# A change to a kernel

A Trainium2 kernel in Tile. Each change is traced through the code before it is run; then its result is given, and at the end why.

## The inputs

From the reference program:

~~~python
kernel_name = 'mk_conv_attn_hybrid_d2_conv_nhwc96_b0d37e'
~~~

The reference program's inputs, by name, type and shape:

~~~text
x: float32 [4, 64, 64, 96]
L0_conv_ln_gamma: float32 [96]
L0_conv_ln_beta: float32 [96]
L0_conv_W_in: float32 [96, 4896]
L0_conv_b_in: float32 [4896]
L0_conv_W_out: float32 [96, 96]
L0_conv_b_out: float32 [96]
L1_attn_Wqkv: float32 [96, 288]
L1_attn_bqkv: float32 [288]
L1_attn_Wff: float32 [96, 96]
L1_attn_bff: float32 [96]
L1_ffn_W1: float32 [384, 96]
L1_ffn_b1: float32 [384]
L1_ffn_W2: float32 [96, 384]
L1_ffn_b2: float32 [96]
~~~

## The kernel

This version passes the check below. Parts that the changes do not touch are left out, as marked.

~~~python
from contextlib import ExitStack
import concourse.bass as bass
import concourse.tile as tile
from concourse import mybir
from concourse.masks import make_identity
from concourse._compat import with_exitstack
F32 = mybir.dt.float32
F32R = mybir.dt.float32r
F16 = mybir.dt.float16
F8 = mybir.dt.float8e5
AF = mybir.ActivationFunctionType
ALU = mybir.AluOpType
AX = mybir.AxisListType
P = 128
B, H, W, C = 4, 64, 64, 96
L = H * W
S = 16
CA = C + 1
J = 4
TC = P * J
NCH = L // TC
N = B * NCH
NCG = C // 32
NSH = S // 4
NT = NCG * NSH
G = 32
GR = C // G
HEADS = 6
D = C // HEADS
HID = 4 * C
NK = HID // P
A0, B0, C0 = 3 * C, 3 * C + C * S, 3 * C + 2 * C * S
FRONT = -22
SUMS = -28
FFN0 = 28
ON_POOL = (1, 3, 6, 10)
XBUFS = 15
# ... lines 38 to 57 left out
):
    nc = tc.nc
    PSUM = bass.MemoryType.PSUM
    ctx.enter_context(tc.manual_schedule())
    const = ctx.enter_context(tc.tile_pool(name="const", bufs=1))
    big = ctx.enter_context(tc.tile_pool(name="big", bufs=2))
    work = ctx.enter_context(tc.tile_pool(name="work", bufs=2))
    small = ctx.enter_context(tc.tile_pool(name="small", bufs=4))
    psum = ctx.enter_context(tc.tile_pool(name="psum", bufs=1, space=PSUM))
    dram = ctx.enter_context(tc.tile_pool(name="dram", bufs=1, space=bass.MemoryType.DRAM))
    BANKS = {"A": 2, "B": 1, "C": 1, "D": 1, "M": 3}
    BUFS = {
# ... lines 70 to 74 left out
    def bank(tag, shape, name):
        return psum.tile(shape, F32, tag=tag, name=name, bufs=BANKS[tag])
    def sb(tag, shape, dtype, name):
        pool = big if tag in ("x", "gx", "z", "rep") else work
        return pool.tile(shape, dtype, tag=tag, name=name, bufs=BUFS[tag])
# ... lines 80 to 89 left out
    def load_x(b, i):
        t = xt[b, i] = sb("x", [P, J, C], F32, f"x_{b}_{i}")
        nc.sync.dma_start(t, x_v[b, i])
    def load_gx(b, i):
        t = gxt[b, i] = sb("gx", [P, J, C], F32, f"gx_{b}_{i}")
        nc.sync.dma_start(t, gx_v[b, i])
    for i in range(NCH):
        load_x(0, i)
        gxt[0, i] = xt[0, i]
    def load_raw(tag, c0, n):
        t = sb(tag, [P, n], F32, f"raw{c0}")
        nc.sync.dma_start(t[0:C, :], w_in[:, c0 : c0 + n])
        nc.sync.dma_start(t[C:P, :], w_in[64:C, c0 : c0 + n])
        return t
    raw0 = load_raw("cha", 0, A0)
    raws = [load_raw("chb", c0, C * S) for c0 in (B0, A0, C0)]
    warm = const.tile([P, 1], F32, name="warm")
# ... lines 107 to 109 left out
    for k, c0 in enumerate((B0, A0, C0)):
# ... lines 111 to 115 left out
    for k, c0 in enumerate((2 * C, 0)):
# ... lines 117 to 120 left out
    gam = const.tile([C, 1], F32, name="gam")
    nc.scalar.dma_start(gam, ln_gamma.unsqueeze(1))
    bet = const.tile([C, 1], F32, name="bet")
    nc.scalar.dma_start(bet, ln_beta.unsqueeze(1))
    b_dug = const.tile([C, 3], F32, name="b_dug")
    for k in range(3):
        nc.scalar.dma_start(b_dug[:, k : k + 1], b_in[k * C : (k + 1) * C].unsqueeze(1))
    ident = const.tile([P, P], F32, name="ident")
    make_identity(nc, ident)
    ones = const.tile([P, P], F32, name="ones")
    nc.gpsimd.memset(ones, 1.0)
    def blocks(name, heads, width, value):
        t = const.tile([C, heads, width], F32, name=name)
        nc.gpsimd.memset(t, value)
        nc.gpsimd.affine_select(
            out=t, in_=t, compare_op=ALU.is_ge, fill=0.0, base=0,
            pattern=[[-width, heads], [0, width]], channel_multiplier=1,
        )
        nc.gpsimd.affine_select(
            out=t, in_=t, compare_op=ALU.is_ge, fill=0.0, base=width - 1,
            pattern=[[width, heads], [0, width]], channel_multiplier=-1,
        )
        return t.rearrange("p h d -> p (h d)")
    third = blocks("third", G, GR, 1.0 / GR)
    mhalf = const.tile([P, J], F32, name="mhalf")
    nc.gpsimd.memset(mhalf, -0.5)
    fold = const.tile([P, 32], F32, name="fold")
# ... lines 148 to 151 left out
    yg = const.tile([CA, TC], F32, name="yg")
    nc.gpsimd.memset(yg[C:CA, :], 1.0)
    xa_t, xal_t = [], []
    for r in range(2):
        t = const.tile([P, J, CA], F32, tag=f"xa{r}", name=f"xa{r}")
        nc.gpsimd.memset(t[:, :, C:CA], 1.0)
        xa_t.append(t)
        t = const.tile([CA, J, P], F32, tag=f"xal{r}", name=f"xal{r}")
        nc.gpsimd.memset(t[C:CA], 1.0)
        xal_t.append(t)
    w_o = const.tile([CA, C], F32, name="w_o")
    w_qkv = const.tile([CA, 3 * C], F32, name="w_qkv")
    w_ff = const.tile([C, C], F32, name="w_ff")
    w_qt = const.tile([CA, CA], F32, name="w_qt")
    kvff = const.tile([CA, C], F32, name="kvff")
    w1_q = const.tile([C, HID], F8, name="w1_q")
    w2_q = const.tile([P, NK, C], F8, name="w2_q")
    b1_q = const.tile([P, NK], F32, name="b1_q")
    b2_q = const.tile([P, C], F32, name="b2_q")
# ... lines 171 to 176 left out
    def load_late():
        nc.sync.dma_start(w_o[0:C, :], w_out)
        nc.sync.dma_start(w_o[C:CA, :], b_out.unsqueeze(0))
        nc.sync.dma_start(w_qkv[0:C, :], wqkv)
        nc.sync.dma_start(w_qkv[C:CA, :], bqkv.unsqueeze(0))
        nc.sync.dma_start(w_ff, wff)
        nc.sync.dma_start(kvff[C:CA, :], bff.unsqueeze(0))
        nc.sync.dma_start(w1_sb, w1.rearrange("(m p) k -> p m k", p=P))
        nc.sync.dma_start(w2_sb, w2)
        nc.sync.dma_start(b1_sb, b1.rearrange("(m p) -> m p", p=P))
        nc.sync.dma_start(b2_sb, b2.partition_broadcast(P))
    def split_low(dst, src, engine):
        engine.tensor_tensor(dst[:, 1], src, dst[:, 0].bitcast(F32), ALU.subtract)
    def split_copies(hi, lo, mixed):
        nc.sync.dma_start(mixed[0:64].bitcast(F32), hi[0:64].bitcast(F32))
        nc.sync.dma_start(mixed[64:P].bitcast(F32), lo[0:64].bitcast(F32))
    def project(ps, wt, split):
        xs, xl = split
        for n, mv in enumerate((xs, xs, xl)):
            nc.tensor.matmul(ps, lhsT=wt[:, n], rhs=mv, start=(n == 0), stop=(n == 2))
    w_dug = const.tile([P, 3, 3 * C], F32R, name="w_dug")
    w_bac = [const.tile([P, 3, NCG, NSH * P], F32R, name=f"w_{k}") for k in range(3)]
    b_bac = const.tile([P, NSH, 3, NCG], F32, name="b_bac")
    b_rep = const.tile([P, 2, NCG], F32, name="b_rep")
    w_rep = sb("rep", [P, 3, 2 * NCG, P], F32R, "w_rep")
    def cols(k, sh):
        return (
            w_bac[k][:, :, :, sh * P : (sh + 1) * P].rearrange("k n g (s c) -> k n g s c", s=4),
            raws[k].rearrange("k (g c s) -> k g s c", g=NCG, s=S)[:, :, sh * 4 : (sh + 1) * 4],
        )
    def high_dug():
        nc.scalar.copy(w_dug[:, 0], raw0)
    def low_dug():
        split_low(w_dug, raw0, nc.gpsimd)
    def repeat(n):
        for k, c0 in enumerate((2 * C, 0)):
            for cg in range(NCG):
                c = c0 + cg * 32
                nc.gpsimd.tensor_copy(
                    w_rep[:, n, k * NCG + cg].rearrange("p (q c) -> p q c", q=4),
                    w_dug[:, n, c : c + 32].unsqueeze(1).to_broadcast([P, 4, 32]),
                )
    def high(k, sh):
        dst, src = cols(k, sh)
        nc.scalar.copy(dst[:, 0], src)
    def low(k, sh, engine):
        split_low(*cols(k, sh), engine)
    bias_v = {}
    def bias_rows():
        row = bias_v[0] = sb("bu", [3 * NCG, NSH * P], F32, "bias")
        nc.vector.tensor_copy(
            row.rearrange("g (s c) -> g s c", s=S), brow.rearrange("g (c s) -> g s c", s=S)
        )
        row = bias_v[1] = sb("bu", [2 * NCG, P], F32, "bias2")
        nc.vector.tensor_copy(
            row.rearrange("g (q c) -> g q c", q=4),
            brow2.unsqueeze(1).to_broadcast([2 * NCG, 4, 32]),
        )
    def bias_turn():
        ps = bias_v[2] = bank("M", [P, NSH + 1, 3 * NCG], "bias_ps")
        for sh in range(NSH):
            nc.tensor.transpose(
                ps[:, sh, :], bias_v[0][:, sh * P : (sh + 1) * P], ident[: 3 * NCG, : 3 * NCG]
            )
        nc.tensor.transpose(ps[:, NSH, 0 : 2 * NCG], bias_v[1], ident[: 2 * NCG, : 2 * NCG])
    def bias_out():
        ps = bias_v[2]
        nc.vector.tensor_copy(b_bac.rearrange("p h k g -> p h (k g)"), ps[:, 0:NSH])
        nc.vector.tensor_copy(b_rep.rearrange("p k g -> p (k g)"), ps[:, NSH, 0 : 2 * NCG])
    def weights_attention():
        ps = bank("M", [C, CA], "wq_ps")
        nc.tensor.transpose(ps, w_qkv[:, 0:C], ident[:CA, :CA])
        nc.vector.tensor_copy(w_qt[0:C, :], ps)
    def weights_ffn1():
        ps = bank("M", [C, HID], "w1_ps")
        for m in range(NK):
            nc.tensor.transpose(ps[:, m * P : (m + 1) * P], w1_sb[:, m, :], ident)
        nc.vector.tensor_copy(w1_q, ps, saturate=False)
    def weights_ffn2():
        ps = bank("M", [P, NK, C], "w2_ps")
        for m in range(NK):
            nc.tensor.transpose(ps[:, m, :], w2_sb[:, m * P : (m + 1) * P], ident[:C, :C])
        nc.vector.tensor_copy(w2_q, ps, saturate=False)
    def weights_bias():
        ps = bank("M", [P, NK], "b1_ps")
        nc.tensor.transpose(ps, b1_sb, ident[:NK, :NK])
        b1_8 = small.tile([P, NK], F8, tag="b1_8", name="b1_8", bufs=1)
        nc.vector.tensor_copy(b1_8, ps, saturate=False)
        nc.vector.tensor_copy(b1_q, b1_8)
        b2_8 = small.tile([P, C], F8, tag="b2_8", name="b2_8", bufs=1)
        nc.vector.tensor_copy(b2_8, b2_sb, saturate=False)
        nc.vector.tensor_copy(b2_q, b2_8)
    class LayerNorm:
        def __init__(self, eps, nm):
            self.eps, self.nm = eps, nm
        def stats(self, src):
            st = small.tile([P, J, 6], F32, tag="st", name=f"st_{self.nm}")
            self.mv = small.tile([P, J, 2], F32, tag="mv", name=f"mv_{self.nm}")
            for j in range(J):
                nc.vector.bn_stats(st[:, j, :], src[:, j, :])
            for j in range(J):
                nc.vector.bn_aggr(self.mv[:, j, :], st[:, j, :])
        def rstd(self, shift=True):
            self.r = small.tile([P, J], F32, tag="rstd", name=f"rstd_{self.nm}")
            nc.gpsimd.tensor_scalar(self.r, self.mv[:, :, 1], self.eps, None, ALU.add)
            self.root()
            if not shift:
                return
            self.nmr = small.tile([P, J], F32, tag="nmr", name=f"nmr_{self.nm}")
            nc.gpsimd.tensor_scalar(self.nmr, self.mv[:, :, 0], -1.0, None, ALU.mult)
            nc.gpsimd.tensor_tensor(self.nmr, self.nmr, self.r, ALU.mult)
        def offset(self):
            self.r = small.tile([P, J], F32, tag="rstd", name=f"rstd_{self.nm}")
            nc.vector.tensor_scalar(self.r, self.mv[:, :, 1], self.eps, None, ALU.add)
        def root(self):
            nc.gpsimd.tensor_tensor(self.r, self.r, mhalf, ALU.pow)
        def apply(self, dst, src):
            for j in range(J):
                nc.scalar.activation(
                    dst[:, j, 0:C], src[:, j, :], AF.Identity,
                    bias=self.nmr[:, j : j + 1], scale=self.r[:, j : j + 1],
                )
        def apply_vector(self, dst, src):
            for j in range(J):
                nc.vector.tensor_scalar(
                    dst[:, j, 0:C], src[:, j, :], self.mv[:, j, 0:1], self.r[:, j : j + 1],
                    ALU.subtract, ALU.mult,
                )
    class Plan:
        HOP = 0.15
        LOOK = 0.3
        def __init__(self, rings, free=None):
            self.rings, self.jobs = rings, []
            self.taken = {r: [] for r in rings}
            self.time = dict(free or {})
            self.rank = 0
        def job(self, engine, cost, fn, *args, after=(), take=(), free=(), late=0.0):
            j = dict(
                engine=engine, cost=cost, fn=fn, args=args, take=take, free=free, late=late,
                after=[a for a in after if a], tail=None, end=None, rank=self.rank,
            )
            self.jobs.append(j)
            return j
        def hold(self, buffer):
            self.taken[buffer.split(":")[0]].append(buffer)
        def run(self, fill=None):
# ... lines 323 to 327 left out
            def tail(j):
                if j["tail"] is None:
                    j["tail"] = j["cost"] + j["late"] + max(
                        (self.HOP + tail(n) for n in j["next"]), default=0.0
                    )
                return j["tail"]
            taken, back = self.taken, {}
            todo = list(self.jobs)
            while todo:
                best = None
                for n, j in enumerate(todo):
                    if any(a["end"] is None for a in j["after"]):
                        continue
                    t = self.time.get(j["engine"], 0.0)
                    for a in j["after"]:
                        hop = 0.0 if a["engine"] == j["engine"] else self.HOP
                        t = max(t, a["end"] + a["late"] + hop)
                    full = False
                    for b in j["take"]:
                        r = b.split(":")[0]
                        if len(taken[r]) >= self.rings[r]:
                            k = taken[r][-self.rings[r]]
                            full = full or k not in back
                            t = max(t, back.get(k, 0.0) + self.HOP)
                    if full:
                        continue
                    key = (t, j["rank"], -tail(j), n)
                    if best is None or t < best[0][0] - self.LOOK or (
                        t < best[0][0] + self.LOOK and key[1:] < best[0][1:]
                    ):
                        best = key, j
                (t, _, _, n), j = best
                todo.pop(n)
                e = j["engine"]
                if fill is not None and e == "PE":
                    for _ in range(int(max(0.0, t - self.time.get(e, t) - 0.2) / 0.3)):
                        fill()
                j["fn"](*j["args"])
                j["end"] = self.time[e] = t + j["cost"]
                for b in j["take"]:
                    taken[b.split(":")[0]].append(b)
                for b in j["free"]:
                    back[b] = j["end"] + j["late"]
    steps = {}
    def at(step, fn, *args):
        steps.setdefault(step, []).append((fn, args))
    gn = {}
    class GroupNorm:
        def __init__(self, b):
            self.b, self.turned = b, {}
            self.mv = small.tile([C, 2], F32, tag="gmv", name=f"gmv_{b}", bufs=2)
        def transpose(self, n, tag, name):
            self.ps = bank(tag, [C, TC], f"{name}_ps_{self.b}_{n}")
            for j in range(J):
                nc.tensor.transpose(
                    self.ps[:, j * P : (j + 1) * P], gxt[self.b, n][:, j, :], ident
                )
        def turn(self, n, tag):
            self.transpose(n, tag, "gx")
            self.turned[n] = self.ps
        def stats(self, n):
            if n == 0:
                self.st = small.tile([C, NCH, 6], F32, tag="gst", name="gst_0", bufs=1)
            nc.vector.bn_stats(self.st[:, n, :], self.turned[n])
        def aggregate(self):
            nc.vector.bn_aggr(self.mv, self.st)
        def first(self):
            self.transpose(0, "M", "gc")
            t = small.tile([C, 1], F32, tag="gc", name=f"gc_{self.b}", bufs=2)
            nc.scalar.activation(self.ps, self.ps, AF.Copy, accum_out=t)
            self.c = small.tile([C, 1], F32, tag="gmc", name=f"gmc_{self.b}", bufs=2)
            nc.scalar.activation(self.c, t, AF.Copy, scale=-1.0 / TC)
            self.s = small.tile([C, 2, NCH], F32, tag="gsq", name=f"gsq_{self.b}", bufs=2)
        def sums(self, n):
            self.transpose(n, "M", "gx")
            for k, fn in enumerate((AF.Identity, AF.Square)):
                nc.scalar.activation(
                    self.ps, self.ps, fn, bias=self.c if k == 0 else 0.0,
                    accum_out=self.s[:, k, n : n + 1],
                )
        def moments(self):
            t = small.tile([C, 2], F32, tag="gt", name=f"gt_{self.b}", bufs=2)
            nc.vector.tensor_reduce(t, self.s, AX.X, ALU.add)
            nc.vector.tensor_scalar_mul(t, t, 1.0 / L)
            nc.gpsimd.tensor_tensor(self.mv[:, 0:1], t[:, 0:1], self.c, ALU.subtract)
            nc.gpsimd.tensor_tensor(t[:, 0:1], t[:, 0:1], t[:, 0:1], ALU.mult)
            nc.gpsimd.tensor_tensor(self.mv[:, 1:2], t[:, 1:2], t[:, 0:1], ALU.subtract)
        def mean(self):
            ps = bank("M", [C, 2], f"gm_ps_{self.b}")
            nc.tensor.matmul(ps[:, 0:1], lhsT=third, rhs=self.mv[:, 0:1], start=True, stop=True)
            self.m = small.tile([C, 2], F32, tag="gm", name=f"gm_{self.b}", bufs=2)
            nc.vector.tensor_copy(self.m[:, 0:1], ps[:, 0:1])
            w = small.tile([C, 1], F32, tag="gw", name=f"gw_{self.b}", bufs=2)
            nc.vector.tensor_tensor(w, self.mv[:, 0:1], ps[:, 0:1], ALU.subtract)
            engine = nc.gpsimd if self.b else nc.vector
            engine.tensor_tensor(w, w, w, ALU.mult)
            engine.tensor_tensor(w, w, self.mv[:, 1:2], ALU.add)
            self.w = w
        def root(self):
            ps = bank("M", [C, 2], f"gv_ps_{self.b}")
            nc.tensor.matmul(ps[:, 0:1], lhsT=third, rhs=self.w, start=True, stop=True)
            v = small.tile([C, 1], F32, tag="gv", name=f"gv_{self.b}", bufs=2)
            nc.vector.tensor_scalar(v, ps[:, 0:1], 1e-5, None, ALU.add)
            nc.gpsimd.tensor_tensor(self.m[:, 1:2], v, mhalf[0:C, 0:1], ALU.pow)
        def diagonal(self, k0=0, k1=2):
            if k0 == 0:
                self.dg = small.tile([C, 2, C], F32, tag="gdg", name=f"gdg_{self.b}", bufs=1)
            for k in range(k0, k1):
                nc.scalar.activation(
                    self.dg[:, k, :], ident[0:C, 0:C], AF.Copy, scale=self.m[:, k : k + 1]
                )
        def spread(self, k0=0, k1=2):
            ps = self.spread_ps = bank("M", [P, k1 - k0, C], f"gmr{k0}_ps_{self.b}")
            nc.tensor.matmul(
                ps.rearrange("p k c -> p (k c)"), lhsT=ones[0:C, :],
                rhs=self.dg[:, k0:k1].rearrange("p k c -> p (k c)"), start=True, stop=True,
            )
        def spread_out(self, k0=0, k1=2):
            if k0 == 0:
                t = self.t = small.tile([P, 2, C], F32, tag="gmr", name=f"gmr_{self.b}", bufs=2)
                gn[self.b] = [t[:, k, :].unsqueeze(1).to_broadcast([P, J, C]) for k in range(2)]
            nc.scalar.copy(self.t[:, k0:k1, :], self.spread_ps)
    def group_norm(b, s0):
        q = {}
        def make():
            q["g"] = GroupNorm(b)
            q["g"].first()
        def call(name, *args):
            getattr(q["g"], name)(*args)
# ... lines 457 to 470 left out
    class Front:
        def __init__(self, b, i):
            self.b, self.i, self.nm = b, i, f"{b}_{i}"
            self.ln = LayerNorm(1e-3, f"c_{self.nm}")
            self.wd = {}
        def centre(self, engine):
            self.t = sb("z", [P, J, C], F32, f"z_{self.nm}")
            engine.tensor_tensor(self.t, xt[self.b, self.i], gn[self.b][0], ALU.subtract)
        def scale(self, engine):
            engine.tensor_tensor(self.t, self.t, gn[self.b][1], ALU.mult)
        def stats(self):
            self.ln.stats(self.t)
        def apply(self):
            self.ln.apply(self.t, self.t)
        def transpose(self):
            self.ps = bank("M", [C, TC], f"xnt_ps_{self.nm}")
            for j in range(J):
                nc.tensor.transpose(self.ps[:, j * P : (j + 1) * P], self.t[:, j, :], ident)
        def affine(self):
            nc.scalar.activation(self.ps, self.ps, AF.Identity, scale=gam, bias=bet)
        def upper(self):
            self.xs = sb("xs", [P, TC], F32R, f"xs_{self.nm}")
            nc.scalar.copy(self.xs[0:C, :], self.ps)
        def low(self):
            lo = sb("lo", [C, TC], F32R, f"lo_{self.nm}")
            xs, xl = self.xs, sb("xl", [P, TC], F32R, f"xl_{self.nm}")
            nc.vector.tensor_tensor(lo, self.ps, xs[0:C, :].bitcast(F32), ALU.subtract)
            nc.sync.dma_start(xs[C:P, :].bitcast(F32), lo[64:C, :].bitcast(F32))
            nc.sync.dma_start(xl[0:64, :].bitcast(F32), lo[0:64, :].bitcast(F32))
            nc.sync.dma_start(xl[64:P, :].bitcast(F32), lo[0:64, :].bitcast(F32))
            split[self.b, self.i] = xs, xl
        def proj(self, k):
            self.ps = bank("M", [C, TC], f"dug{k}_ps_{self.nm}")
            project(self.ps, w_dug[:, :, k * C : (k + 1) * C], split[self.b, self.i])
        def d_out(self):
            self.dd = sb("dd", [C, 2, TC], F32, f"dd_{self.nm}")
            nc.scalar.activation(self.dd[:, 0], self.ps, AF.Identity, bias=b_dug[:, 2:3])
            rep[self.b, self.i] = sb("rep", [P, 2, NCG, TC], F32, f"rep_{self.nm}")
        def du_out(self):
            nc.vector.scalar_tensor_tensor(
                self.dd[:, 1], self.ps, b_dug[:, 0:1], self.dd[:, 0], ALU.add, ALU.mult
            )
        def low_in_place(self, n):
            if n == 0:
                split[self.b, self.i] = self.xs, sb("xl", [P, TC], F32R, f"xl_{self.nm}")
            xs, xl = split[self.b, self.i]
            dst, c0, c1 = ((xs[C:P], 64, C), (xl[0:64], 0, 64), (xl[64:P], 0, 64))[n]
            nc.vector.tensor_tensor(dst, self.ps[c0:c1], xs[c0:c1].bitcast(F32), ALU.subtract)
        def wide(self, k, cg):
            ps = self.wd[k, cg] = bank("M", [P, TC], f"wide{k}{cg}_ps")
            project(ps, w_rep[:, :, k * NCG + cg], split[self.b, self.i])
        def wide_d(self, cg):
            if cg == 0:
                rep[self.b, self.i] = sb("rep", [P, 2, NCG, TC], F32, f"rep_{self.nm}")
            nc.scalar.activation(
                rep[self.b, self.i][:, 0, cg], self.wd[0, cg], AF.Identity,
                bias=b_rep[:, 0, cg : cg + 1],
            )
        def wide_du(self, cg):
            t = rep[self.b, self.i]
            nc.vector.scalar_tensor_tensor(
                t[:, 1, cg], self.wd[1, cg], b_rep[:, 1, cg : cg + 1], t[:, 0, cg],
                ALU.add, ALU.mult,
            )
        def write(self):
            self.dr = dram.tile([2, C, TC], F32, tag="dd", name=f"ddd_{self.nm}", bufs=3)
            nc.sync.dma_start(self.dr.rearrange("k p n -> p k n"), self.dd)
        def read(self):
            src = self.dr.rearrange("k (g c) n -> c (k g) n", c=32)
            t = rep[self.b, self.i].rearrange("p k g n -> p (k g) n")
            for q in range(4):
                nc.sync.dma_start(t[q * 32 : (q + 1) * 32], src)
        def gate_out(self):
            gate[self.b, self.i] = sb("gate", [C, TC], F32, f"gate_{self.nm}")
            nc.scalar.activation(
                gate[self.b, self.i], self.ps, AF.Sigmoid, bias=b_dug[:, 1:2]
            )
    def front(b, i, s0, f=None):
        s = s0 + FRONT
        if f is None:
# ... lines 551 to 572 left out
    class Tile:
        def __init__(self, k):
            self.k = k
            self.g, self.r = divmod(k, NT)
            self.sh, self.cg = divmod(self.r, NCG)
            self.b, self.i = divmod(self.g, NCH)
            self.nm = f"{self.b}_{self.i}_{self.sh}_{self.cg}"
            self.cols = slice(self.sh * P, (self.sh + 1) * P)
            self.on_pool = self.r in ON_POOL
        def proj(self, tag, wt):
            ps = bank(tag, [P, TC], f"{tag}ps_{self.nm}")
            project(ps, wt[:, :, self.cg, self.cols], split[self.b, self.i])
            return ps
        def bias(self, k):
            return b_bac[:, self.sh, k, self.cg : self.cg + 1]
        def b_proj(self):
            self.b_ps = self.proj("B", w_bac[0])
        def b_copy(self):
            self.bu = sb("bu", [P, TC], F32, f"bu_{self.nm}")
            nc.scalar.activation(self.bu, self.b_ps, AF.Identity, bias=self.bias(0))
        def b_mul(self):
            nc.gpsimd.tensor_tensor(
                self.bu, self.bu, rep[self.b, self.i][:, 1, self.cg], ALU.mult
            )
        def a_proj(self):
            self.a_ps = self.proj("A", w_bac[1])
        def a_mul(self):
            nc.vector.scalar_tensor_tensor(
                self.a_ps, self.a_ps, self.bias(1), rep[self.b, self.i][:, 0, self.cg],
                ALU.add, ALU.mult,
            )
        def scan(self):
            self.h = sb("h", [P, TC], F32, f"h_{self.nm}")
            nc.vector.tensor_tensor_scan(
                self.h, self.a_ps, self.bu,
                0.0 if self.i == 0 else state[self.sh, self.cg], ALU.mult, ALU.add,
            )
        def keep(self):
            if self.i < NCH - 1:
                st = small.tile(
                    [P, 1], F32, tag=f"state{self.sh}{self.cg}", name=f"state_{self.nm}", bufs=2
                )
                nc.scalar.copy(st, self.h[:, TC - 1 : TC])
                state[self.sh, self.cg] = st
        def c_proj(self):
            self.c_ps = self.proj("CD"[self.k % 2], w_bac[2])
        def slot(self):
            if (self.g, self.sh) not in chs:
                chs[self.g, self.sh] = sb(
                    "chb" if self.sh else "cha", [P, NCG, TC], F32, f"ch_{self.nm}"
                )
            return chs[self.g, self.sh][:, self.cg, :]
        def c_mul(self):
            nc.vector.scalar_tensor_tensor(
                self.slot(), self.c_ps, self.bias(2), self.h, ALU.add, ALU.mult
            )
        def c_copy(self):
            self.ch = self.slot()
            nc.scalar.activation(self.ch, self.c_ps, AF.Identity, bias=self.bias(2))
        def c_mul_pool(self):
            nc.gpsimd.tensor_tensor(self.ch, self.ch, self.h, ALU.mult)
    y_ps = {}
    def gather(g, sh):
        nc.gpsimd.dma_start(chs[g, 0], chs.pop((g, sh)), accum_op=ALU.add)
    def state_sum(g, last=None, first=None):
        if not first:
            y_ps[g] = bank("M" if last is None else "B", [C, TC], f"y_ps_{g}")
        t = chs.pop((g, last or 0))
        for cg in range(NCG):
            nc.tensor.matmul(
                y_ps[g][cg * 32 : (cg + 1) * 32, :], lhsT=fold, rhs=t[:, cg, :],
                start=not first, stop=(last is None or last == NSH - 1),
                tile_position=(0, 32 * cg), skip_group_check=True,
            )
    xat, grams = {}, {}
    K = N * NT
# ... lines 649 to 655 left out
    def tail(b, i, s0):
        nm, g = f"{b}_{i}", b * NCH + i
        v, ln = {}, LayerNorm(1e-5, f"a_{nm}")
        t, xa = xt[b, i], xa_t[i % 2]
        def gated():
            nc.vector.tensor_tensor(yg[0:C, :], y_ps.pop(g), gate.pop((b, i)), ALU.mult)
        def project_out():
            ps = v["ps"] = bank("B" if phase["end"] else "M", [P, J, C], f"o_ps_{nm}")
            for j in range(J):
                nc.tensor.matmul(
                    ps[:, j, :], lhsT=yg[:, j * P : (j + 1) * P], rhs=w_o, start=True, stop=True
                )
        def residual():
            nc.vector.tensor_tensor(t, v["ps"], t, ALU.add)
        def transpose():
            ps = v["ps"] = bank("C" if phase["end"] else "M", [C, J, P], f"xat_ps_{nm}")
            for j in range(J):
                nc.tensor.transpose(ps[:, j, :], xa[:, j, 0:C], ident)
        def keep():
            v["xat"] = sb("xat", [C, J, P], F32, f"xat_{nm}")
            nc.scalar.copy(v["xat"], v["ps"])
        def spill():
            d = xat[b, i] = dram.tile([C, J, P], F32, tag="xat", name=f"xatd_{nm}", bufs=NCH + 4)
            nc.sync.dma_start(d, v["xat"])
        def gram():
            ps = v["gram"] = bank("B" if phase["end"] else "M", [CA, CA], f"gram_ps_{nm}")
            for j in range(J):
                nc.tensor.matmul(
                    ps, lhsT=xa[:, j, :], rhs=xa[:, j, :], start=(j == 0), stop=(j == J - 1)
                )
        def gram_out():
            if i == 0:
                grams[b] = work.tile([CA, CA], F32, tag="gram", name=f"gram_{b}", bufs=1)
                v["add"] = grams[b]
            else:
                v["add"] = work.tile([CA, CA], F32, tag="gadd", name=f"gadd_{nm}", bufs=1)
            nc.scalar.copy(v["add"], v["gram"])
        def gram_sum():
            nc.vector.tensor_tensor(grams[b], v["gram"], grams[b], ALU.add)
        def gram_add():
            nc.gpsimd.tensor_tensor(grams[b], grams[b], v["add"], ALU.add)
        plan = [
            (5, state_sum, g), (6, gated), (7, project_out), (8, residual), (8, ln.stats, t),
            (9, ln.rstd), (12, ln.apply, xa, t), (14, transpose), (15, keep), (16, spill),
            (21, gram), (22, gram_out),
        ]
# ... lines 702 to 708 left out
        end.rank = 0
        job, a = end.job, None
        if s0 == K:
            for sh, late in ((0, 0.0), (2, 0.0), (3, 2.4)):
                w = job(f"wait{sh}", late, lambda: None)
                a = job("PE", 0.5, state_sum, g, sh, sh > 0, after=[a, w],
                        take=["B:y"] if sh == 0 else [])
# ... lines 716 to 720 left out
        else:
            job("wait", 0.0, lambda: None, take=[f"mv:a{i}"])
        if s0 == K:
            applied = job("DVE", 1.3, ln.apply_vector, xa, t, after=[a], free=[f"mv:a{i}"])
# ... lines 725 to 732 left out
    def attn_matrix(b, s0):
        v = {}
        def mm(shape, nm, lhsT, rhs):
            v["ps"] = bank("B" if phase["end"] else "M", shape, f"{nm}_ps_{b}")
            nc.tensor.matmul(v["ps"], lhsT=lhsT(), rhs=rhs(), start=True, stop=True)
        def gk():
            v["gk"] = work.tile([CA, C], F32, tag="gk", name=f"gk_{b}", bufs=1)
            nc.vector.tensor_copy(v["gk"], v["ps"])
        def kv():
            v["kv"] = work.tile([C, C], F32, tag="kv", name=f"kv_{b}", bufs=1)
            nc.vector.tensor_tensor(v["kv"], v["ps"], hmask, ALU.mult)
        def ff():
            nc.vector.tensor_copy(kvff[0:C, :], v["ps"])
        def r():
            rmat[b] = work.tile([CA, C], F32, tag="rmat", name=f"rmat_{b}", bufs=2)
            nc.vector.tensor_copy(rmat[b], v["ps"])
# ... lines 749 to 754 left out
        end.rank, a = 0, end.last.get("gram")
# ... lines 756 to 762 left out
    def ffn(b, i, s0):
        nm = f"{b}_{i}"
        v, ln = {}, LayerNorm(1e-5, f"f_{nm}")
        t = xt[b, i]
        def tile_of(tag, drain_tag, shape, dtype, name):
            return sb(drain_tag if phase["end"] else tag, shape, dtype, f"{name}_{nm}")
        def fetch():
            v["xa"] = xal_t[i % 2]
            nc.sync.dma_start(v["xa"][0:C], xat.pop((b, i)))
        def attention():
            ps = v["ps"] = bank("A" if phase["end"] else "M", [P, J, C], f"a_ps_{nm}")
            for j in range(J):
                nc.tensor.matmul(
                    ps[:, j, :], lhsT=v["xa"][:, j, :], rhs=rmat[b], start=True, stop=True
                )
        def residual():
            nc.vector.tensor_tensor(t, v["ps"], t, ALU.add)
        def apply():
            v["xn"] = tile_of("xn2", "bu", [P, J, C], F32, "xn2")
            (ln.apply_vector if b == B - 1 else ln.apply)(v["xn"], t)
        def transpose():
            ps = v["ps"] = bank("C" if phase["end"] else "M", [C, TC], f"xq_ps_{nm}")
            for j in range(J):
                nc.tensor.transpose(ps[:, j * P : (j + 1) * P], v["xn"][:, j, :], ident)
        def quant_in():
            v["xq"] = tile_of("xq", "h", [C, TC], F8, "xq")
            nc.scalar.activation(v["xq"], v["ps"], AF.Copy, saturate=False)
        def hidden(m):
            v["h", m] = bank("M", [P, TC], f"h_ps{m}_{nm}")
            nc.tensor.matmul(
                v["h", m], lhsT=w1_q[:, m * P : (m + 1) * P], rhs=v["xq"], start=True, stop=True
            )
        def relu(m):
            if m == 0:
                v["hq"] = sb("hq", [P, NK, TC], F8, f"hq_{nm}")
            h16 = sb("h16", [P, TC], F16, f"h16_{m}_{nm}")
            nc.scalar.copy(h16, v["h", m])
            hr = sb("hr", [P, TC], F16, f"hr_{m}_{nm}")
            nc.scalar.activation(hr, h16, AF.Relu, bias=b1_q[:, m : m + 1])
            nc.scalar.activation(v["hq"][:, m, :], hr, AF.Copy, saturate=False)
        def round_hidden(m):
            if m == 0:
                v["h16"] = sb("rep", [P, NK, TC], F16, f"h16_{nm}")
            nc.scalar.copy(v["h16"][:, m, :], v["h", m])
        def relu_vector(m):
            h = v["h16"][:, m, :]
            nc.vector.tensor_scalar(h, h, b1_q[:, m : m + 1], 0.0, ALU.add, ALU.max)
        def quant():
            v["hq"] = sb("bu", [P, NK, TC], F8, f"hq_{nm}")
            nc.scalar.activation(v["hq"], v["h16"], AF.Copy, saturate=False)
        def project_out():
            ps = v["ps"] = bank("A" if phase["end"] else "M", [P, J, C], f"y2_ps_{nm}")
            for j in range(J):
                for m in range(NK):
                    nc.tensor.matmul(
                        ps[:, j, :], lhsT=v["hq"][:, m, j * P : (j + 1) * P], rhs=w2_q[:, m, :],
                        start=(m == 0), stop=(m == NK - 1),
                    )
        def round_out():
            v["y16"] = tile_of("y16", "xs", [P, J, C], F16, "y16")
            if phase["end"] and i % 2:
                nc.vector.tensor_copy(v["y16"], v["ps"])
            else:
                nc.scalar.copy(v["y16"], v["ps"])
        def bias_out():
            v["yb"] = tile_of("yb", "xl", [P, J, C], F16, "yb")
            nc.gpsimd.tensor_tensor(
                v["yb"], v["y16"], b2_q.unsqueeze(1).to_broadcast([P, J, C]), ALU.add
            )
        def total():
            v["o"] = tile_of("o", "z", [P, J, C], F32, "o")
            nc.gpsimd.tensor_tensor(v["o"], t, v["yb"], ALU.add)
        def store():
            nc.sync.dma_start(out_v[b, i], v["o"])
        plan = [
            (min(-4, K - 4 - s0) if b < B - 1 else 0, fetch),
            (0, attention), (1, residual), (1, ln.stats, t), (2, ln.rstd),
            (5, apply), (7, transpose), (8, quant_in),
            (9, hidden, 0), (10, relu, 0), (11, hidden, 1), (12, relu, 1),
            (13, hidden, 2), (14, relu, 2), (15, project_out), (16, round_out),
            (17, bias_out), (18, total), (19, store),
        ]
        done = [fn for n, fn, *args in plan if s0 + n < K]
        for n, fn, *args in plan:
            if s0 + n < K:
                at(s0 + n, fn, *args)
        if store in done:
            return
        end.rank = 1 + b * NCH + i
        assert relu not in done
        if fetch in done and attention not in done:
            end.hold(f"xal:{nm}")
        def job(engine, cost, fn, *args, **kw):
            if fn not in done:
                return end.job(engine, cost, fn, *args, **kw)
            return None
        a = job("SP", 0.5, fetch, after=[end.last.get((b, i))], late=2.5, take=[f"xal:{nm}"])
        a = job("PE", 0.46, attention, after=[a, b == B - 1 and end.last["r"]], take=[f"A:a{nm}"],
                free=[f"xal:{nm}"])
        a = job("DVE", 0.57, residual, after=[a], free=[f"A:a{nm}"])
        a = job("DVE", 1.1, ln.stats, t, after=[a], take=[f"mv:{nm}"])
        vector = b == B - 1
        a = job("POOL", 1.3 if vector else 1.8, ln.rstd, not vector, after=[a])
        a = job("DVE" if vector else "ACT", 1.3 if vector else 1.55, apply, after=[a], take=[f"bu:x{nm}"], free=[f"mv:{nm}"])
        a = job("PE", 0.45, transpose, after=[a], take=[f"C:{nm}"], free=[f"bu:x{nm}"])
        a = job("ACT", 0.6, quant_in, after=[a], take=[f"h:{nm}"], free=[f"C:{nm}"] if a else [])
        r, h, c = [], None, None
        for m in range(NK):
            h = job("PE", 0.24, hidden, m, after=[a, h], take=[f"M:{m}{nm}"], free=[f"h:{nm}"] if m == 2 else [])
# ... lines 872 to 876 left out
        a = job(*(("DVE", 0.56) if i % 2 else ("ACT", 0.48)), round_out, after=[a], take=[f"xs:{nm}"], free=[f"A:y{nm}"])
        a = job("POOL", 0.95, bias_out, after=[a], take=[f"xl:{nm}"], free=[f"xs:{nm}"])
        a = job("POOL", 0.92, total, after=[a], take=[f"z:{nm}"], free=[f"xl:{nm}"])
        job("SP", 0.5, store, after=[a], late=2.5, free=[f"z:{nm}"])
    START = 6
    tiles = {k: Tile(k) for k in range(START + 3)}
    def planned_start():
        plan = Plan({"A": 2, "B": 1, "C": 1, "D": 1, "M": 3, "bu": 5, "h": 3})
        plan.LOOK = 0.3
        job = plan.job
        def land(what, time):
            return job(what, time, lambda: None)
        def mm(cost, fn, *args, after, key):
            return job("PE", cost, fn, *args, after=after, take=[key])
        q, first, second = GroupNorm(0), Front(0, 0), Front(0, 1)
        x = [land(f"x{n}", 3.6 + 0.8 * n) for n in range(NCH)]
        raw = [land(f"raw{n}", t) for n, t in enumerate((15.8, 19.8, 24.0))]
        a = []
        for n in range(NCH):
# ... lines 896 to 904 left out
        g = []
        for n, a in enumerate((m, r)):
            a = job("ACT", 0.37, q.diagonal, n, n + 1, after=[a, *g])
            a = mm(0.75, q.spread, n, n + 1, after=[a], key=f"M:s{n}")
            g = [job("ACT", 0.25, q.spread_out, n, n + 1, after=[a], free=[f"M:s{n}"])]
            if n == 0:
                c = job("DVE", 0.56, first.centre, nc.vector, after=g)
        hd = job("ACT", 0.43, high_dug, after=[land("raw", 11.9)])
        ld = job("POOL", 0.8, low_dug, after=[hd])
        wd = job("SP", 1.0, split_copies, w_dug[:, 0], w_dug[:, 1], w_dug[:, 2], after=[ld], late=2.2)
        wr = [job("POOL", 2.2, repeat, n, after=[ld]) for n in range(2)]
        w = {"rep": job("SP", 1.0, split_copies, *(w_rep[:, n] for n in range(3)), after=wr, late=2.2)}
        for sh in range(NSH):
            plan.rank = 0
            for k in range(3):
                t = job("ACT", 0.83, high, k, sh, after=[raw[k]])
                if sh < 2:
                    t = job("DVE", 0.8, low, k, sh, nc.vector, after=[t])
                else:
                    t = job("POOL", 1.1, low, k, sh, nc.gpsimd, after=[t])
                v = w_bac[k][:, :, :, sh * P : (sh + 1) * P]
                w[k, sh] = job("SP", 1.0, split_copies, *(v[:, n] for n in range(3)), after=[t], late=2.4)
        plan.rank = 0
        a = job("DVE", 0.56, first.scale, nc.vector, after=[c, *g])
        a = job("DVE", 1.1, first.stats, after=[a])
        a = job("DVE", 0.07, first.ln.offset, after=[a])
        a = job("POOL", 1.05, first.ln.root, after=[a])
        a = job("DVE", 1.3, lambda: first.ln.apply_vector(first.t, first.t), after=[a])
        a = mm(0.5, first.transpose, after=[a], key="M:x")
        a = job("ACT", 0.74, first.affine, after=[a])
        a = job("ACT", 0.58, first.upper, after=[a])
        for n in range(3):
            a = job("DVE", 0.7, first.low_in_place, n, after=[a], free=["M:x"] if n == 2 else [])
        d, u = [], []
        for cg in range(NCG):
            t = mm(0.7, first.wide, 0, cg, after=[a, w["rep"]], key=f"M:d{cg}")
            d.append(job("ACT", 0.69, first.wide_d, cg, after=[t, b, *d[-1:]], free=[f"M:d{cg}"]))
            t = mm(0.7, first.wide, 1, cg, after=[t], key=f"M:u{cg}")
            u.append(job("DVE", 0.74, first.wide_du, cg, after=[t, d[-1]], free=[f"M:u{cg}"]))
        last = [None] * 3
        s, on_pool = None, {}
        for k in range(START + 3):
            n, (sh, cg) = tiles[k], divmod(k, NCG)
            plan.rank = 0
            last[0] = t = mm(0.7, n.b_proj, after=[a, w[0, sh], last[0]], key=f"B:{k}")
            t = job("ACT", 0.69, n.b_copy, after=[t], take=[f"bu:{k}"], free=[f"B:{k}"])
            if k < START + 2:
                bu = job("POOL", 1.3, n.b_mul, after=[t, u[cg]])
            if k < START + 1:
                last[1] = t = mm(0.7, n.a_proj, after=[a, w[1, sh], last[1]], key=f"A:{k}")
                t = job("DVE", 0.75, n.a_mul, after=[t, d[cg]])
            if k < START:
                s = job("DVE", 1.25, n.scan, after=[t, bu, s], take=[f"h:{k}"],
                        free=[f"A:{k}", f"bu:{k}"])
                c = f"{'CD'[k % 2]}:{k}"
                last[2] = t = mm(0.7, n.c_proj, after=[a, w[2, sh], last[2]], key=c)
                if n.on_pool:
                    t = job("ACT", 0.69, n.c_copy, after=[t], free=[c])
                    if k < START - 1:
                        job("POOL", 1.3, n.c_mul_pool, after=[t, s], free=[f"h:{k}"])
                else:
                    job("DVE", 0.75, n.c_mul, after=[t, s], free=[c, f"h:{k}"])
                if k < START - 1:
                    job("ACT", 0.2, n.keep, after=[s])
        plan.rank = 1
        a = job("POOL", 1.0, second.centre, nc.gpsimd, after=g)
        a = job("POOL", 1.0, second.scale, nc.gpsimd, after=[a])
        a = job("DVE", 1.1, second.stats, after=[a])
        a = job("POOL", 1.8, second.ln.rstd, after=[a])
        a = job("ACT", 1.55, second.apply, after=[a])
        plan.rank = -1
        a = mm(0.5, second.transpose, after=[a, land("then", 38.0)], key="M:x2")
        a = job("ACT", 0.74, second.affine, after=[a])
        a = job("ACT", 0.58, second.upper, after=[a])
        b = job("DVE", 0.7, second.low, after=[a], free=["M:x2"], late=2.9)
        plan.rank = 3
        a = mm(0.7, first.proj, 1, after=[u[-1], wd], key="M:gate")
        job("ACT", 0.68, first.gate_out, after=[a], free=["M:gate"])
        plan.rank = -1
        a = mm(0.7, second.proj, 2, after=[b], key="M:d2")
        a = job("ACT", 0.69, second.d_out, after=[a], free=["M:d2"])
        b = mm(0.7, second.proj, 0, after=[a], key="M:u2")
        a = job("DVE", 0.74, second.du_out, after=[a, b], free=["M:u2"])
        a = job("SP", 0.5, second.write, after=[a], late=3.4)
        job("SP", 1.8, second.read, after=[a])
        plan.rank = 4
        job("SP", 0.5, load_gx, 1, 0, after=[land("free0", 34.0)])
        job("SP", 4.0, load_late, after=[land("free1", 37.0)])
        awake = []
        def stay_awake():
            if hasattr(tiles[1], "c_ps"):
                return
            if not awake:
                awake.append(bank("D", [P, TC], "awake0"))
            nc.tensor.matmul(
                awake[0][:, 0:P], lhsT=ident, rhs=ident, start=True, stop=True
            )
        plan.run(stay_awake)
        return second
    second = planned_start()
    for n, fn in enumerate((weights_attention, weights_ffn1, weights_ffn2, weights_bias)):
        at(NT + 8 + NT * n, fn)
    for b in range(B):
        for i in range(NCH):
            g = b * NCH + i
            s0 = g * NT
            if g:
                front(b, i, s0, second if g == 1 else None)
            for n, sh in ((7, 1), (10, 2), (13, 3)):
                if g < N - 1 or sh == 1:
                    at(s0 + n, gather, g, sh)
            at(s0 + NT, tail, b, i, s0 + NT)
# ... lines 1017 to 1021 left out
    def call(step):
        todo = steps.get(step, [])
        n = 0
        while n < len(todo):
            fn, args = todo[n]
            fn(*args)
            n += 1
    for s in range(min(steps), START):
        call(s)
    for s in range(START, K):
        if 0 <= s + 3 < K:
            tiles[s + 3] = Tile(s + 3)
            tiles[s + 3].b_proj()
            tiles[s + 3].b_copy()
        if 0 <= s + 1 < K:
            tiles[s + 1].a_proj()
        if 0 <= s < K:
            tiles[s].c_proj()
        if 0 <= s - 1 < K:
            tiles[s - 1].keep()
        if 0 <= s + 2 < K:
            tiles[s + 2].b_mul()
        if 0 <= s - 1 < K and tiles[s - 1].on_pool:
            tiles[s - 1].c_mul_pool()
        if 0 <= s < K:
            tiles[s].scan()
        if 0 <= s + 1 < K:
            tiles[s + 1].a_mul()
        if 0 <= s < K and not tiles[s].on_pool:
            tiles[s].c_mul()
        call(s)
        if 0 <= s < K and tiles[s].on_pool:
            tiles[s].c_copy()
    phase["end"] = True
    for s in sorted(steps):
# ... lines 1057 to 1059 left out
    def stay_awake():
        nc.tensor.matmul(
            awake, lhsT=w_dug[:, 0, 0:P], rhs=w_bac[0][:, 0, 0], start=True, stop=True
        )
    end.run(stay_awake)
_INS = [
# ... lines 1066 to 1069 left out
_OUTS = [((B, H, W, C), "float32")]
def kernel(**inputs):
# ... lines 1072 to 1078 left out
    for name in _INS:
        a = _np.ascontiguousarray(inputs[name])
        arrays[f"in_{name}_dram"] = a
        args.append(nc.dram_tensor(f"in_{name}_dram", a.shape, _mybir.dt.from_np(a.dtype), kind="ExternalInput").ap())
    for i, (shape, dtype) in enumerate(_OUTS):
        dt = _mybir.dt.from_np(_np.dtype(dtype))
        args.append(nc.dram_tensor(f"out_{i}_dram", shape, dt, kind="ExternalOutput").ap())
# ... lines 1086 to 1091 left out
~~~

## The check

Each version is built for the chip and then run in the instruction-level simulator with its race detector on. The run must end, and the outputs must be finite and agree with the reference within bounds. A version can fail by a data race, a semaphore race, a deadlock, NaN or inf, wrong values, a read of memory that it has not written, or a refusal by the build. The simulator fills memory that was never written with NaN and refuses most reads of bytes that still belong to an earlier tile. Tile gives a tile its slot at its first write; tiles of one tag take their slots in the order in which the code first writes them, while other ready work may be reordered; a deadlock over slots is found when the kernel is built.

## Change 1, to the kernel above

~~~diff
--- before.py
+++ after.py
@@ -208,14 +208,13 @@
         nc.scalar.copy(w_dug[:, 0], raw0)
     def low_dug():
         split_low(w_dug, raw0, nc.gpsimd)
-    def repeat(n):
-        for k, c0 in enumerate((2 * C, 0)):
-            for cg in range(NCG):
-                c = c0 + cg * 32
-                nc.gpsimd.tensor_copy(
-                    w_rep[:, n, k * NCG + cg].rearrange("p (q c) -> p q c", q=4),
-                    w_dug[:, n, c : c + 32].unsqueeze(1).to_broadcast([P, 4, 32]),
-                )
+    def repeat(n, k):
+        c0 = (2 * C, 0)[k]
+        nc.scalar.copy(
+            w_rep[:, n, k * NCG : (k + 1) * NCG].rearrange("p g (q c) -> p g q c", q=4),
+            w_dug[:, n, c0 : c0 + C].rearrange("p (g c) -> p g c", g=NCG).unsqueeze(2)
+            .to_broadcast([P, NCG, 4, 32]),
+        )
     def high(k, sh):
         dst, src = cols(k, sh)
         nc.scalar.copy(dst[:, 0], src)
@@ -268,7 +267,7 @@
         nc.vector.tensor_copy(b2_q, b2_8)
     class LayerNorm:
         def __init__(self, eps, nm):
-            self.eps, self.nm = eps, nm
+            self.eps, self.nm, self.r = eps, nm, None
         def stats(self, src):
             st = small.tile([P, J, 6], F32, tag="st", name=f"st_{self.nm}")
             self.mv = small.tile([P, J, 2], F32, tag="mv", name=f"mv_{self.nm}")
@@ -360,7 +359,7 @@
                 todo.pop(n)
                 e = j["engine"]
                 if fill is not None and e == "PE":
-                    for _ in range(int(max(0.0, t - self.time.get(e, t) - 0.2) / 0.3)):
+                    for _ in range(int(max(0.0, t - self.time.get(e, t) - 0.4) / 0.4)):
                         fill()
                 j["fn"](*j["args"])
                 j["end"] = self.time[e] = t + j["cost"]
@@ -882,8 +881,9 @@
     tiles = {k: Tile(k) for k in range(START + 3)}
     def planned_start():
         plan = Plan({"A": 2, "B": 1, "C": 1, "D": 1, "M": 3, "bu": 5, "h": 3})
-        plan.LOOK = 0.3
+        plan.LOOK = 0.6
         job = plan.job
+        plan.rank = -5
         def land(what, time):
             return job(what, time, lambda: None)
         def mm(cost, fn, *args, after, key):
@@ -909,22 +909,25 @@
             g = [job("ACT", 0.25, q.spread_out, n, n + 1, after=[a], free=[f"M:s{n}"])]
             if n == 0:
                 c = job("DVE", 0.56, first.centre, nc.vector, after=g)
+        calm = land("calm", 29.0)
         hd = job("ACT", 0.43, high_dug, after=[land("raw", 11.9)])
         ld = job("POOL", 0.8, low_dug, after=[hd])
         wd = job("SP", 1.0, split_copies, w_dug[:, 0], w_dug[:, 1], w_dug[:, 2], after=[ld], late=2.2)
-        wr = [job("POOL", 2.2, repeat, n, after=[ld]) for n in range(2)]
+        wr = [job("ACT", 0.45, repeat, n, k, after=[(hd, ld)[n]]) for n in range(2) for k in range(2)]
         w = {"rep": job("SP", 1.0, split_copies, *(w_rep[:, n] for n in range(3)), after=wr, late=2.2)}
         for sh in range(NSH):
-            plan.rank = 0
+            plan.rank = 3 * sh - 3
             for k in range(3):
                 t = job("ACT", 0.83, high, k, sh, after=[raw[k]])
                 if sh < 2:
                     t = job("DVE", 0.8, low, k, sh, nc.vector, after=[t])
                 else:
-                    t = job("POOL", 1.1, low, k, sh, nc.gpsimd, after=[t])
+                    plan.rank = 1 if k == 0 else 3 * sh - 3
+                    t = job("POOL", 1.3, low, k, sh, nc.gpsimd, after=[t, calm])
+                    low_b = t if k == 0 else low_b
                 v = w_bac[k][:, :, :, sh * P : (sh + 1) * P]
                 w[k, sh] = job("SP", 1.0, split_copies, *(v[:, n] for n in range(3)), after=[t], late=2.4)
-        plan.rank = 0
+        plan.rank = -4
         a = job("DVE", 0.56, first.scale, nc.vector, after=[c, *g])
         a = job("DVE", 1.1, first.stats, after=[a])
         a = job("DVE", 0.07, first.ln.offset, after=[a])
@@ -937,6 +940,7 @@
             a = job("DVE", 0.7, first.low_in_place, n, after=[a], free=["M:x"] if n == 2 else [])
         d, u = [], []
         for cg in range(NCG):
+            plan.rank = cg - 4
             t = mm(0.7, first.wide, 0, cg, after=[a, w["rep"]], key=f"M:d{cg}")
             d.append(job("ACT", 0.69, first.wide_d, cg, after=[t, b, *d[-1:]], free=[f"M:d{cg}"]))
             t = mm(0.7, first.wide, 1, cg, after=[t], key=f"M:u{cg}")
@@ -945,21 +949,24 @@
         s, on_pool = None, {}
         for k in range(START + 3):
             n, (sh, cg) = tiles[k], divmod(k, NCG)
-            plan.rank = 0
+            plan.rank = k - 3
             last[0] = t = mm(0.7, n.b_proj, after=[a, w[0, sh], last[0]], key=f"B:{k}")
             t = job("ACT", 0.69, n.b_copy, after=[t], take=[f"bu:{k}"], free=[f"B:{k}"])
+            plan.rank = k - 2
             if k < START + 2:
                 bu = job("POOL", 1.3, n.b_mul, after=[t, u[cg]])
+            plan.rank = k - 2
             if k < START + 1:
                 last[1] = t = mm(0.7, n.a_proj, after=[a, w[1, sh], last[1]], key=f"A:{k}")
                 t = job("DVE", 0.75, n.a_mul, after=[t, d[cg]])
+            plan.rank = k
             if k < START:
                 s = job("DVE", 1.25, n.scan, after=[t, bu, s], take=[f"h:{k}"],
                         free=[f"A:{k}", f"bu:{k}"])
                 c = f"{'CD'[k % 2]}:{k}"
                 last[2] = t = mm(0.7, n.c_proj, after=[a, w[2, sh], last[2]], key=c)
                 if n.on_pool:
-                    t = job("ACT", 0.69, n.c_copy, after=[t], free=[c])
+                    t = job("ACT", 0.69, n.c_copy, after=[t, low_b], free=[c])
                     if k < START - 1:
                         job("POOL", 1.3, n.c_mul_pool, after=[t, s], free=[f"h:{k}"])
                 else:
@@ -967,32 +974,32 @@
                 if k < START - 1:
                     job("ACT", 0.2, n.keep, after=[s])
         plan.rank = 1
-        a = job("POOL", 1.0, second.centre, nc.gpsimd, after=g)
+        a = job("POOL", 1.0, second.centre, nc.gpsimd, after=[*g, calm])
         a = job("POOL", 1.0, second.scale, nc.gpsimd, after=[a])
         a = job("DVE", 1.1, second.stats, after=[a])
         a = job("POOL", 1.8, second.ln.rstd, after=[a])
         a = job("ACT", 1.55, second.apply, after=[a])
-        plan.rank = -1
+        plan.rank = 2
         a = mm(0.5, second.transpose, after=[a, land("then", 38.0)], key="M:x2")
         a = job("ACT", 0.74, second.affine, after=[a])
         a = job("ACT", 0.58, second.upper, after=[a])
         b = job("DVE", 0.7, second.low, after=[a], free=["M:x2"], late=2.9)
-        plan.rank = 3
+        plan.rank = 5
         a = mm(0.7, first.proj, 1, after=[u[-1], wd], key="M:gate")
         job("ACT", 0.68, first.gate_out, after=[a], free=["M:gate"])
-        plan.rank = -1
+        plan.rank = 2
         a = mm(0.7, second.proj, 2, after=[b], key="M:d2")
         a = job("ACT", 0.69, second.d_out, after=[a], free=["M:d2"])
         b = mm(0.7, second.proj, 0, after=[a], key="M:u2")
         a = job("DVE", 0.74, second.du_out, after=[a, b], free=["M:u2"])
         a = job("SP", 0.5, second.write, after=[a], late=3.4)
         job("SP", 1.8, second.read, after=[a])
-        plan.rank = 4
+        plan.rank = 6
         job("SP", 0.5, load_gx, 1, 0, after=[land("free0", 34.0)])
         job("SP", 4.0, load_late, after=[land("free1", 37.0)])
         awake = []
         def stay_awake():
-            if hasattr(tiles[1], "c_ps"):
+            if first.ln.r is None or hasattr(tiles[1], "c_ps"):
                 return
             if not awake:
                 awake.append(bank("D", [P, TC], "awake0"))
~~~

### Trace

1. Hunks in diff order.
- `repeat(n, k)`: six Pool copies per `n` become one ACT copy per (n, k), reading `w_dug`, writing `w_rep`.
- `LayerNorm.__init__`: `self.r = None`.
- `run`: the number of `fill()` calls per PE gap changes.
- `planned_start`: `LOOK` 0.6, first rank -5.
- `calm` landing at 29.0; `wr` is four ACT jobs; ranks in the weight loop change; Pool `low` waits for `calm`; `low_b` is recorded.
- Ranks of the `first` chain, the `wide` jobs and the tile jobs change; `c_copy` also waits for `low_b`.
- `second.centre` waits for `calm`; ranks 2, 5 and 6 later.
- `stay_awake`: returns while `first.ln.r is None` (tag "D").

2. Shapes in `repeat`. `w_rep` is [P, 3, 6, 128]; `w_rep[:, n, k*3:(k+1)*3]` is [P, 3, 128], and the rearrange with q=4 gives [P, 3, 4, 32]. The source `w_dug[:, n, c0 : c0 + C]` is [P, 96], rearranged to [P, 3, 32], unsqueezed at 2 and broadcast to [P, 3, 4, 32]. For k=0, c0=192; for k=1, c0=0. The old code sent c = c0 + 32·cg to group k·3+cg, repeated over q, which is the same map. The four calls write groups 0..5 of n=0 and n=1.

3. Is the operand form legal on ACT? Source and destination are SBUF, with one partition dim and three free dims. `high` already gives `nc.scalar.copy` [P, 3, 4, 32] operands with an F32R output. A repeated source step of 0 is only a read pattern. ACT computes in fp32 and the input already holds F32R values, so rounding again changes nothing. The new element is an F32R input to ACT, a 4-byte type; the Trainium skill does not mention a restriction on it there.

4. Are the sources of `repeat` written first? `after=[(hd, ld)[n]]`: n=0 reads `w_dug[:, 0]`, written by `high_dug` (hd); n=1 reads `w_dug[:, 1]`, written by `low_dug` (ld). `run` skips a job while any predecessor has `end` None, so the writer is emitted first and Tile sees the dependency. `w["rep"]` runs after all four and then fills `w_rep[:, 2]` from planes 0 and 1; `wide` waits for `w["rep"]`.

5. `stay_awake`: `first.ln` exists because `Front.__init__` builds it, and `r` now has a value before `offset`, so no attribute error arises. Could `awake0` be created after tile 1's `c_ps` has the only D bank? `hasattr(tiles[1], "c_ps")` returns first. The fill happens before `j["fn"]`, so any `awake0` precedes `c_ps` in PE order, and nothing reads it. A different count of matmuls into that bank changes no value, since each has `start=True`.

6. `low_b`. The loop reaches sh=2, k=0 before any other use, so the name is bound; the conditional evaluates `low_b` only for k=1, 2. At sh=3, k=0 it is assigned again, so the final value is `low(0, 3)`, not `low(0, 2)`. Does that produce a circle? `low(0, 3)` waits for `high(0, 3)` and `calm`; `high(0, 3)` waits for `raw[0]` alone. None of these takes a ring, so none waits on `c_copy`.

7. What the dependency guards: `slot()` gives sh=1 tiles the tag "chb", which `raws` also uses. The first raws tile is `raws[0]`, whose last readers are the `high(0, sh)` and `low(0, sh)`. The bufs line is left out. If the new ch tile takes the slot of `raws[0]`, the slot returns after `low(0, 3)`. Who first writes it? Tile 3 by `c_copy`, or tiles 4 and 5 by `c_mul`. All need `c_proj(3)` through `last[2]`; `c_proj(3)` takes D:3, which needs D:1 in `back`, set by `c_copy(1)`, which waits for `low_b`. So every planned chb write is emitted after the last use of `raws[0]`, a tighter order than before.

8. "M" ring of 3. A take needs `taken[r][-3]` in `back`, so the reader of the displaced bank is already emitted. A jam would need, say, d1, d2 and u1 held while `wide_d(0)` lacks d0. The d jobs become ready together and the rank `cg - 4` orders them -4, -3, -2, so d0 goes first and `wide_d(0)` can free it.
Key names repeat: `M:d{cg}` at cg=2 equals "M:d2" of `second.proj(2)`, and likewise "M:u2". A stale `back` matters only if three later takes follow. After second's d2 come u2, itself after `d_out`, and gate at most. The lookup then reaches the entry before d2, so the stale entry is never consulted wrongly. The transposition of `second` waits for 38.0, well behind the rank -4 chain.

9. "h" ring of 3. `h:k` is freed by `c_mul` or `c_mul_pool`, while `keep` also reads h and frees nothing in the plan. Could `scan(k+3)` on DVE be emitted before `keep(k)`, and ACT then wait on a later DVE job? Ranks: `keep(k)` has k. For k=1, competitors of rank below 1 are the early `wide_d` and `b_copy` jobs up to 3; equal-rank ones are `b_copy(4)`, `c_copy(1)` and `second.apply`. `scan(4)` starts at least two scans (2.5) after `scan(1)`, and `keep` costs 0.2, so room for it exists. `b_copy(8)` needs bu:3 from `scan(3)` and has rank 5, behind `keep(0)`. No stall is shown, but exact planned times depend on lines left out.

10. Is `b_bac` written before `b_copy`? `wide_d` names `b`, presumably the bias job in the left-out lines, and `b_copy` names only its projection. `b_proj` needs `low_in_place(2)`, far along the group norm chain, and the bias jobs come early; rank -5 is set before those lines and moves them earlier if it is not reset there.

11. "rep" order: `w_rep` is first written by `repeat`, then `rep_0_0` by `wide_d(0)`, then `rep_0_1` by `second.read`. `wide_d` follows `w["rep"]`, and `read` comes after `second.write`, behind the 38.0 landing and a long chain. The last `wide` reads `w_rep` before that. Order of first writes is unchanged.

12. Pool and SP: `second.centre` and `low` only gain a wait on the timing stand-in `calm`, whose function emits nothing. `split_copies` follows its `low` through `after=[t]`. `b_mul` still follows `u[cg]`. Every printed data edge of the removed `wr` jobs has a counterpart.

13. Weighing: no printed line shows a lost dependency, an illegal operand or a wrong index. The riskiest new access is the ACT write of `w_rep[:, 1]`, closed by `after=[(hd, ld)[n]]`; the residual risk is a slot deadlock from the new emission order, chiefly `keep` against "h", which the ranks make unlikely. The forecast is that the version passes.

Verdict before the run: it passes the check (chance of passing: 80 in 100).

### Result

The version passed the check.

## Why change 1 passed

A near version deadlocked:

~~~text
DeadlockException: Deadlock detected!
Tile ch_0_0_1_0_561 (needed by I-562, InstActivation from kernel.py::630) is waiting for a slot of tag 'chb' of pool 'work' (bufs=3); all of that tag's slots are held by raw1824_93, raw288_96, raw3360_99.
Tile Bps_0_0_2_2_600 (needed by I-601, InstMatmult from kernel.py::196) is waiting for a slot of tag 'B' of pool 'psum' (bufs=1); all of that tag's slots are held by Bps_0_0_2_1_565.
If the tiles on a line above must be live at the same time, raise bufs= for their tag or give some of them another tag.
  line 1091, in kernel: with _tile.TileContext(nc) as tc:
~~~

From that version to this one:

~~~diff
--- before.py
+++ after.py
@@ -923,5 +923,7 @@
                     t = job("DVE", 0.8, low, k, sh, nc.vector, after=[t])
                 else:
+                    plan.rank = 1 if k == 0 else 3 * sh - 3
                     t = job("POOL", 1.3, low, k, sh, nc.gpsimd, after=[t, calm])
+                    low_b = t if k == 0 else low_b
                 v = w_bac[k][:, :, :, sh * P : (sh + 1) * P]
                 w[k, sh] = job("SP", 1.0, split_copies, *(v[:, n] for n in range(3)), after=[t], late=2.4)
@@ -965,5 +967,5 @@
                 last[2] = t = mm(0.7, n.c_proj, after=[a, w[2, sh], last[2]], key=c)
                 if n.on_pool:
-                    t = job("ACT", 0.69, n.c_copy, after=[t], free=[c])
+                    t = job("ACT", 0.69, n.c_copy, after=[t, low_b], free=[c])
                     if k < START - 1:
                         job("POOL", 1.3, n.c_mul_pool, after=[t, s], free=[f"h:{k}"])
~~~

The weak point is tag `chb`. The message gives it `bufs=3`, and the three `raws` tiles fill it. The planner's rings are "A", "B", "C", "D", "M", "bu" and "h"; it does not model `chb`. The first `ch` tile at sh=1 comes from `c_copy` of tile 3 and needs a raw slot back. `raws[0]` is read up to `low(0, 3)`, on Pool.

In the near version `c_copy` waited only for its projection. It had rank 3, while `low(0, 3)` had rank 6, so nothing kept the copy from being emitted first. The message shows `ch_0_0_1_0_561` waiting with all three raws held, and `Bps_0_0_2_2_600` waiting behind `Bps_0_0_2_1_565`. Likely `b_copy` of tile 7 sits behind the blocked copy on ACT, whose instructions `tc.manual_schedule()` keeps in the order written, and the release in turn needs work behind that copy; the message does not name that last link.

`after=[t, low_b]` closes this. `low_b` ends as `low(0, 3)`, and `run` skips a job while `any(a["end"] is None for a in j["after"])`, so the last reader of `raws[0]` precedes the copy in the code. Rank 1 brings that `low` forward. The deciding rule comes from the code and the message: a reused slot's last reader must not depend on work queued behind the tile that waits for it. A simulator pass says nothing certain about the chip.

The trace in hindsight. The forecast was right. Step 7 decided it, with step 6: `low_b` is `low(0, 3)`, and the first `ch` tile of tag `chb` follows it. The result settles step 9's `keep` doubt and step 13's "residual risk" for this schedule; the near version broke at `chb` instead.

Step 9 is false: "competitors of rank below 1 are the early `wide_d` and `b_copy` jobs up to 3" omits `keep(0)` and the three `high(k, 1)` jobs, all rank 0. Its list of equal-rank jobs is false too: it omits `high(1, 2)` and `high(1, 3)`, which are made while `plan.rank` is still the 1 set for the `low` with k=0. Step 12 is false: "only gain a wait" omits that Pool `low` goes from cost 1.1 to 1.3 and changes rank.

Step 7 rested on the left-out bufs line, step 10 on the left-out bias jobs, and step 9 on planned times that were not computed.

To carry over. When a change reorders a hand-planned schedule, list the tags that the planner does not model. For each reused slot, check that the last reader of the old tile does not depend on work queued behind the first write of the new one.
